# A change to a kernel

A Trainium2 kernel in raw Bass. Each change is traced through the code before it is run; then its result is given, and at the end why.

## The inputs

From the reference program:

~~~python
kernel_name = 'mk_lm_tower_d1_tok_ids768_r4_43e9fb'
~~~

The reference program's inputs, by name, type and shape:

~~~text
x: int32 [64, 128]
L0_tok_weight: float32 [50257, 192]
L0_attn_gate1: float32 []
L0_attn_in_proj_w: float32 [1030, 192]
L0_attn_conv_w: float32 [640, 4]
L0_attn_conv_b: float32 [640]
L0_attn_dt_bias: float32 [6]
L0_attn_A_log: float32 [6]
L0_attn_D: float32 [6]
L0_attn_norm_w: float32 [384]
L0_attn_out_proj_w: float32 [192, 384]
L0_ffn_Wsc: float32 [192, 4]
L0_ffn_bsc: float32 [4]
L0_ffn_W1c: float32 [4, 192, 768]
L0_ffn_b1c: float32 [4, 768]
L0_ffn_W2c: float32 [4, 768, 192]
L0_ffn_b2c: float32 [4, 192]
L0_ffn_Wsu: float32 [192, 4]
L0_ffn_bsu: float32 [4]
L0_ffn_W1u: float32 [4, 192, 768]
L0_ffn_b1u: float32 [4, 768]
L0_ffn_W2u: float32 [4, 768, 192]
L0_ffn_b2u: float32 [4, 192]
~~~

## The kernel

This version passes the check below. Parts that the changes do not touch are left out, as marked.

~~~python
from contextlib import ExitStack
import concourse.bass as bass
# ... lines 3 to 8 stand in the diff
ds = bass.ds
P = 128
SEQS, L = 64, 128
NT = SEQS * L
D = 192
DB = D - P
GS = 4
NG = SEQS // GS
# ... lines 17 to 22 left out
F = 768
FC = F // P
FH = F // 2
NE = 4
CAP = NT // NE
LIST = NT
# ... lines 29 to 36 stand in the diff
CREDIT = 1
MAGIC = 12582912.0
QMAX, QEPS, LNEPS = 127.0, 1e-8, 1e-5
NO_SLOT = 40000.0
STEPS = dict(quant=4, clip=4, tap=10, dt0=1, soft=12, ssd=4, h1=2, pick1=2, pick2=11, find=6)
def wait(eng, sem, value):
    if not (isinstance(value, int) and value <= 0):
        eng.wait_ge(sem, value)
def wait_apart(eng, sem, value, marks):
    if not (isinstance(value, int) and value <= 0):
        eng.wait_ge(sem, value)
        if not isinstance(value, int):
            eng.sem_inc(marks, 1)
class Chain:
    def __init__(self, eng, sem, turn, steps):
        self.eng, self.sem, self.base, self.steps, self.n = eng, sem, turn * steps, steps, 0
    def __call__(self, ins, marks=None):
        self.n += 1
        ins.then_inc(self.sem, 1)
        if marks is None:
            self.eng.wait_ge(self.sem, self.base + self.n)
        else:
            wait_apart(self.eng, self.sem, self.base + self.n, marks)
# ... lines 60 to 74 left out
def build(nc, A, out):
    with ExitStack() as ctx:
        def sb(name, shape, dt=F32, c=ctx):
            return c.enter_context(nc.sbuf_tensor(name, shape, dt))
        def sem(name):
            return ctx.enter_context(nc.semaphore(name))
# ... lines 81 to 83 left out
        list_c = nc.dram_tensor("list_c", [NLIST, 1], I32, kind="Internal").ap()
        list_u = nc.dram_tensor("list_u", [NLIST, 1], I32, kind="Internal").ap()
        out_rows = out.rearrange("b l c -> (b l) c")
        ident = sb("ident", [P, P])
        ones = sb("ones", [P, P])
        le = sb("le", [P, P])
        lt = sb("lt", [P, P])
# ... lines 91 to 95 left out
        xids = sb("xids", [P, SEQS + GS], I32)
        w4 = sb("w4", [P, NE])
        conf = sb("conf", [P, SEQS])
        ohc = sb("ohc", [P, SEQS, NE])
# ... lines 100 to 115 stand in the diff
        cw, cb = sb("cw", [P, XT, TAPS], c=a), sb("cb", [P, XT], c=a)
        wo = sb("wo", [P, ZT, D], c=a)
        nw, dskip = sb("nw", [P, ZT], c=a), sb("dskip", [P, ZT], c=a)
        dtb, nega = sb("dtb", [P, HEADS], c=a), sb("nega", [P, HEADS], c=a)
# ... lines 120 to 148 left out
        oh = sb("oh", [P, GS, 2, NE], c=a)
        m8, e8, s8 = (sb(n, [P, GS, 2], c=a) for n in ("m8", "e8", "s8"))
        dst = sb("dst", [P, GS, NE], c=a)
        dest = sb("dest", [P, GS], c=a)
# ... lines 153 to 161 stand in the diff
        zero = sb("zero", [P, SEQS])
        drop = sb("drop", [P, SEQS])
        slotf = sb("slotf", [P, SEQS])
        slot4, tok4 = sb("slot4", [P, 2, GS], I32), sb("tok4", [P, 2, GS], I32)
# ... lines 166 to 177 stand in the diff
        s_idx = sem("gather_index")
        s_gath = [sem(f"gathered{p}") for p in range(2)]
        s_ve, s_rstd, s_xn, s_hx = sem("var1"), sem("rstd1_s"), sem("xn_s"), sem("hx_s")
        s_tr1, s_xt = sem("transposed1"), sem("xt_s")
        s_mm, s_ci, s_cv, s_xbc, s_z = sem("projected"), sem("conv_started"), sem("conv_done"), sem("xbc_s"), sem("z_s")
        s_zc = sem("z_copied")
        s_nm2, s_nr2 = sem("mean_times_rstd"), sem("shift2_s")
        s_dtp, s_dab, s_u, s_dt = sem("dt_projected"), sem("dt_abs"), sem("dt_exp"), sem("dt_s")
        s_sl, s_sg, s_e, s_cx, s_xd, s_m, s_yp, s_yd, s_y2 = (sem(n) for n in (
            "seg_left", "seg_sums", "decays", "cb_and_x", "xd_s", "mixed", "y_product", "y_read", "y_gated"))
        s_sq, s_sqa, s_ssq, s_ms, s_rs, s_o, s_h1, s_ve2, s_rstd2, s_xn2 = (sem(n) for n in (
            "y_squared", "y_squares_added", "y_sums", "mean_square", "rms", "out_product", "h1_s", "var2", "rstd2_s", "xn2_s"))
        s_tr2, s_x2t, s_rt, s_d, s_el, s_oh, s_pf, s_dest = (sem(n) for n in (
            "transposed2", "x2t_s", "routers", "logits", "router_exp", "one_hot", "prefixes", "dest_s"))
        s_st = [sem(f"stored{p}") for p in range(2)]
        s_sc = [sem(f"listed{p}") for p in range(2)]
        c_pool, c_sqa = sem("pool_chain"), sem("chain_squares")
        ch = {n: sem(f"chain_{n}") for n in STEPS}
        s_cmp, s_cnt, s_tab, s_slot = sem("compared"), sem("counted"), sem("tiles_listed"), sem("slots_found")
        s_s4 = sem("slot_copied")
# ... lines 198 to 236 stand in the diff
            eng.dma_start(b2_[:, :], b2).then_inc(done, 16)
        def experts_sp(sp, m):
            sp.wait_ge(s_tab, m + 1)
            if m == 0:
                sp.wait_ge(s_fill, 48)
                for p in range(2):
                    sp.wait_ge(s_sc[p], 64 * (NG // 2))
# ... lines 244 to 254 stand in the diff
            for dst_, src in (
                (xids[:, 0:SEQS], A["x_t"]), (win_a[:, :], A["w_in"][0:P, :]), (win_b[:, :], A["w_in"][P:D, :]),
                (cw[:, :, :], A["conv_w"].rearrange("(m p) k -> p m k", p=P)),
                (cb[:, :], A["conv_b"]),
# ... lines 259 to 263 left out
            ):
                sp.dma_start(dst_, src).then_inc(s_wa, 16)
            sp.wait_ge(s_const, 1)
# ... lines 267 to 273 stand in the diff
                    sp.wait_ge(s_xn2, g + 1)
                    sp.dma_start(hr_by_seq[:, ds(GS * g, GS), :], hr[:, (u + 1) % 2, :, :]).then_inc(s_st[(u + 1) % 2], 16)
            pipeline(sp, body)
# ... lines 277 to 279 left out
        def _(pool):
            chain = [0]
            def link(ins):
                chain[0] += 1
                ins.then_inc(c_pool, 1)
                pool.wait_ge(c_pool, chain[0])
# ... lines 286 to 298 left out
            for s_ in (s_oh, s_el, s_dest, s_scd, *s_st):
                pool.sem_inc(s_, CREDIT)
# ... lines 301 to 303 left out
            def gather(g, u):
                p = u % 2
                wait_apart(pool, s_ve, g - 1, marks_pool)
                nc.gpsimd.tensor_copy(gidx[:, p, :], xids[:, ds(GS * g, GS)]).then_inc(s_idx, 1)
                wait_apart(pool, s_idx, g + 1, marks_pool)
                for j in range(GS):
                    nc.gpsimd.indirect_dma_start(
                        out=gath[:, p, j, :], out_offset=None, in_=A["table"][:, :],
                        in_offset=bass.IndirectOffsetOnAxis(ap=gidx[:, p, j:j + 1], axis=0)).then_inc(s_gath[p], 16)
            def body(i, u):
                g1, g2, g3, g4, g5 = stages(i, u)
                def seg_left(g, p, j):
                    wait_apart(pool, s_dt, g + 1, marks_pool)
                    wait_apart(pool, s_sg, GS * g + j - 1, marks_pool)
# ... lines 318 to 320 left out
                def gate_y(j):
# ... lines 322 to 324 left out
                    if j == 0:
                        wait_apart(pool, s_z, g3 + 1, marks_pool)
                        wait_apart(pool, s_zc, ZT * (g3 + 1), marks_pool)
                    wait_apart(pool, s_yd, GS * g3 + j + 1, marks_pool)
# ... lines 329 to 337 left out
                if g4 is not None:
                    wait_apart(pool, s_ms, g4 + 1, marks_pool)
# ... lines 340 to 342 left out
                if g1 is not None:
                    wait_apart(pool, s_ve, g1 + 1, marks_pool)
                    nc.gpsimd.tensor_tensor(rstd1[:, u % 2, :], ve1[:, u % 2, :], neghalf[:, :], ALU.pow).then_inc(s_rstd, 1)
                    wait_apart(pool, s_rstd, g1 + 1, marks_pool)
                    wait_apart(pool, s_tr1, 2 * g1, marks_pool)
# ... lines 348 to 354 left out
                if g1 is not None:
                    wait_apart(pool, s_xn, g1 + 1, marks_pool)
                    wait_apart(pool, s_h1, 2 * (g1 - 3), marks_pool)
# ... lines 358 to 361 left out
                if g4 is not None:
                    wait_apart(pool, s_ve2, g4 + 1, marks_pool)
                    nc.gpsimd.tensor_tensor(rstd2[:, :], ve2[:, :], neghalf[:, :], ALU.pow).then_inc(s_rstd2, 1)
                    wait_apart(pool, s_rstd2, g4 + 1, marks_pool)
                    nc.gpsimd.tensor_tensor(nm2[:, :], mv2[:, :, 0], rstd2[:, :], ALU.mult).then_inc(s_nm2, 1)
                    wait_apart(pool, s_nm2, g4 + 1, marks_pool)
# ... lines 368 to 371 left out
                if g5 is not None:
                    p = u % 2
                    wait_apart(pool, s_dest, CREDIT + g5 + 1, marks_pool)
                    for j in range(GS):
                        nc.gpsimd.indirect_dma_start(
                            out=list_c[:, :], out_offset=bass.IndirectOffsetOnAxis(ap=desti[:, p, j:j + 1], axis=0),
                            in_=toki[:, p, j:j + 1], in_offset=None).then_inc(s_sc[p], 16)
                if g5 is not None:
                    wait_apart(pool, s_sc[u % 2], 64 * (earlier(i, u, 4) + 1), marks_pool)
                    pool.sem_inc(s_scd, 1)
            gather(0, 0)
            wait_apart(pool, s_fill, 48, marks_pool)
            pipeline(pool, body)
            def list_dropped(i, p):
                wait_apart(pool, s_su[p], 64 * i, marks_pool)
                g = 2 * i + p
                nc.gpsimd.tensor_copy(slot4[:, p, :], slot_u[:, ds(GS * g, GS)])
                nc.gpsimd.tensor_copy(tok4[:, p, :], tok[:, ds(GS * g, GS)]).then_inc(s_s4, 1)
                wait_apart(pool, s_s4, g + 1, marks_pool)
                for j in range(GS):
                    nc.gpsimd.indirect_dma_start(
                        out=list_u[:, :], out_offset=bass.IndirectOffsetOnAxis(ap=slot4[:, p, j:j + 1], axis=0),
                        in_=tok4[:, p, j:j + 1], in_offset=None,
# ... lines 395 to 441 stand in the diff
        def _(act):
            act.wait_ge(s_wa, n_wa)
            nc.scalar.activation(nega[:, :], nega[:, :], ACT.Exp).then_inc(s_pe_, 1)
            nc.scalar.activation(gate[:, :], gate[:, :], ACT.Exp, scale=-1.0).then_inc(s_sig, 1)
            def body(i, u):
# ... lines 447 to 455 left out
                def start(m):
# ... lines 457 to 465 left out
                    elif m == XT:
                        nc.scalar.copy(zs[:, p, m - XT, :], mm[m % 2][:, :]).then_inc(s_zc, 1)
                    else:
                        nc.scalar.activation(zs[:, p, m - XT, :], mm[m % 2][:, :], ACT.Silu).then_inc(s_zc, 1)
# ... lines 470 to 477 left out
                def from_tp(g, k, half):
                    rows = (P, DB)[half]
                    if g is None:
                        return
                    if k == 2:
                        act.wait_ge(s_tr2, 2 * g + half + 1)
                        wait(act, s_rt, g)
                        nc.scalar.copy((x2t_a, x2t_b)[half][:, :], tp[0:rows, :]).then_inc(s_x2t, 1)
                    else:
                        act.wait_ge(s_tr1, 2 * g + half + 1)
                        wait(act, s_mm, (XT + ZT) * (g - 1))
                        nc.scalar.copy((xt_a, xt_b)[half][:, u % 2, :], tp[0:rows, :]).then_inc(s_xt, 1)
# ... lines 490 to 518 left out
                if g4 is not None:
                    p = (u + 1) % 2
                    act.wait_ge(s_nr2, g4 + 1)
                    for j in range(GS):
                        last = nc.scalar.activation(hr[:, p, j, D:2 * D], hr[:, p, j, 0:D], ACT.Identity,
                                                    bias=nm2[:, j:j + 1], scale=rstd2[:, j:j + 1])
# ... lines 525 to 545 stand in the diff
            mmul = nc.tensor.matmul
            pe.wait_ge(s_const, 1)
            pe.wait_ge(s_wa, n_wa)
            pe.wait_ge(s_prep, 1)
            def body(i, u):
# ... lines 551 to 622 left out
                def out_product(q):
                    if g4 is None:
                        return
                    wait(pe, s_h1, 2 * g4 + q)
                    if q == 0:
                        pe.wait_ge(s_ms, g4 + 1)
                        wait(pe, s_d, g4)
                    for j in range(2):
                        for c in range(ZT):
                            last = mmul(misc[:, OUTC + j * D:OUTC + (j + 1) * D],
                                        ybuf[:, (u + 1) % 2, c, (2 * q + j) * L:(2 * q + j + 1) * L],
                                        wo[:, c, :], start=(c == 0), stop=(c == ZT - 1))
                    last.then_inc(s_o, 1)
                def to_tp(g, k, half):
                    if g is None:
                        return
                    rows, c0 = (P, DB)[half], half * P
# ... lines 640 to 647 left out
                    else:
                        wait_apart(pe, (s_xt, s_x2t)[k - 1], 2 * g + 1, marks_pe)
# ... lines 650 to 667 left out
                def prefixes():
# ... lines 669 to 674 left out
                    mmul(misc[:, PFC:PFC + GS * NE], ones[:, :], acc[:, 0:GS, :], start=False, stop=True).then_inc(s_pf, 1)
# ... lines 676 to 702 left out
                to_tp(g1, 1, 1)
                prefixes()
                y(3)
# ... lines 706 to 782 stand in the diff
            v = nc.vector
            ts, tt, stt = v.tensor_scalar, v.tensor_tensor, v.scalar_tensor_tensor
            n_setup = [0]
            def link(ins):
                n_setup[0] += 1
                ins.then_inc(c_setup, 1)
                dve.wait_ge(c_setup, n_setup[0])
# ... lines 790 to 794 left out
            ts(nega[:, :], nega[:, :], -1.0, None, ALU.mult).then_inc(s_prep, 1)
# ... lines 796 to 817 left out
            def body(i, u):
# ... lines 819 to 965 left out
                def places():
# ... lines 967 to 977 left out
                    v.tensor_copy(toki[:, p, :], tok[:, ds(GS * g5, GS)]).then_inc(s_dest, 1)
# ... lines 979 to 1008 left out
            def link(ins):
                nf[0] += 1
                ins.then_inc(c_find, 1)
                dve.wait_ge(c_find, nf[0])
            dve.wait_ge(s_dest, CREDIT + NG)
# ... lines 1014 to 1049 stand in the diff
            link(v.memset(thr[:, :], 0.0))
            by_e = lambda t_: t_[:, :, :].rearrange("p b e -> p e b")
            confb = conf[:, :].unsqueeze(1).broadcast_to([P, NE, SEQS])
# ... lines 1053 to 1062 stand in the diff
                link(v.tensor_reduce(tot[:, :], counts, AX.X, ALU.add))
                link(ts(tot[:, :], tot[:, :], float(CAP), None, ALU.is_ge))
                link(tt(tot[:, :], tot[:, :], step[:, :], ALU.mult))
                link(tt(thr[:, :], thr[:, :], tot[:, :], ALU.add))
# ... lines 1067 to 1088 stand in the diff
                link(ts(tmp[:, :, :], tmp[:, :, :], -1.0, 1.0, ALU.mult, ALU.add))
                link(tt(tmp[:, :, :], tmp[:, :, :], by_e(ohc), ALU.mult))
                link(v.tensor_reduce(drop[:, :], tmp[:, :, :].rearrange("p e b -> p b e"), AX.X, ALU.add))
                link(tt(cmp_[:, :, :], by_e(ohu), drop[:, :].unsqueeze(1).broadcast_to([P, NE, SEQS]), ALU.mult))
                for e in range(NE):
# ... lines 1094 to 1140 stand in the diff
    import numpy as np
    import concourse.bacc as bacc
# ... lines 1143 to 1148 stand in the diff
        "d_skip": np.repeat(np.asarray(L0_attn_D), HD).reshape(ZT, P).T, "norm_w": np.asarray(L0_attn_norm_w).reshape(ZT, P).T,
        "gate": rows(L0_attn_gate1), "w_out": np.asarray(L0_attn_out_proj_w).T,
# ... lines 1151 to 1162 stand in the diff
    for name in _INS:
        arrays[f"in_{name}_dram"] = np.ascontiguousarray(a[name])
        args[name] = nc.dram_tensor(f"in_{name}_dram", arrays[f"in_{name}_dram"].shape,
                                    mybir.dt.from_np(arrays[f"in_{name}_dram"].dtype), kind="ExternalInput").ap()
# ... lines 1167 to 1170 left out
~~~

## The check

Each version is built for the chip and then run in the instruction-level simulator with its race detector on. The run must end, and the outputs must be finite and agree with the reference within bounds. A version can fail by a data race, a semaphore race, a deadlock, NaN or inf, wrong values, a read of memory that it has not written, or a refusal by the build. The simulator fills memory that was never written with NaN and refuses most reads of bytes that still belong to an earlier tile.

## Change 1, to the kernel above

~~~diff
--- before.py
+++ after.py
@@ -3,6 +3,7 @@
 from concourse import mybir
 F32 = mybir.dt.float32
 I32 = mybir.dt.int32
+BF16 = mybir.dt.bfloat16
 ALU = mybir.AluOpType
 ACT = mybir.ActivationFunctionType
 AX = mybir.AxisListType
@@ -29,8 +30,9 @@
 NLIST = NE * LIST + P
 DUMMY = NT
 UT = 4
-CT = (NT // P + NE - 1 + UT - 1) // UT * UT
-DT_ = ((NT - CAP) // P + NE - 1 + UT - 1) // UT * UT
+TL = UT * P
+TT = (NT // TL + NE, (NT - CAP) // TL + NE)
+TS = NT // TL
 BITS = 28
 SEARCH = BITS // UT
 LISTING = SEARCH + 2
@@ -100,16 +102,16 @@
         ohu = sb("ohu", [P, SEQS, NE])
         acc = sb("acc", [P, GS + 1, NE])
         w1a = sb("w1a", [P, NE * F])
-        w1b = sb("w1b", [DB + 1, NE * F])
+        w1b = sb("w1b", [P, NE * FH])
         w2s = sb("w2s", [P, NE * FC * D])
-        b2s = sb("b2s", [1, NE * D])
-        tile_c = sb("tile_c", [1, 2, CT], I32)
-        tile_u = sb("tile_u", [1, 2, DT_], I32)
-        turns_u = sb("turns_u", [1, 1], I32)
+        b1s, b2s = sb("b1s", [P, NE * FC]), sb("b2s", [P, NE * D])
+        turn_of = [sb(f"turn_of{m}", [1, 2, TT[m]], I32) for m in range(2)]
+        turns_e = [sb(f"turns_e{m}", [1, 2, NE], I32) for m in range(2)]
+        turns_n = [sb(f"turns_n{m}", [1, 1], I32) for m in range(2)]
         lst = sb("lst", [1, 4, NE])
-        trow = sb("trow", [1, 4, CT])
+        trow = sb("trow", [1, 4, TT[0]])
         slot_u = sb("slot_u", [P, SEQS], I32)
-        iota = sb("iota", [1, CT])
+        iota = sb("iota", [1, TT[0]])
         base_e = sb("base_e", [1, NE])
         a = ctx.enter_context(ExitStack())
         win_a, win_b = sb("win_a", [P, PROJ], c=a), sb("win_b", [DB, PROJ], c=a)
@@ -153,9 +155,9 @@
         desti, toki = sb("desti", [P, 2, GS], I32, c=a), sb("toki", [P, 2, GS], I32, c=a)
         a.close()
         w1a_u = sb("w1a_u", [P, NE * F])
-        w1b_u = sb("w1b_u", [DB + 1, NE * F])
+        w1b_u = sb("w1b_u", [P, NE * FH])
         w2s_u = sb("w2s_u", [P, NE * FC * D])
-        b2s_u = sb("b2s_u", [1, NE * D])
+        b1s_u, b2s_u = sb("b1s_u", [P, NE * FC]), sb("b2s_u", [P, NE * D])
         key, cmp_, eqk = sb("key", [P, NE, SEQS]), sb("cmp_", [P, NE, SEQS]), sb("eqk", [P, NE, SEQS])
         scn, tmp = sb("scn", [P, NE, SEQS]), sb("tmp", [P, NE, SEQS])
         thr, cand, tot, step, need = (sb(n, [P, NE]) for n in ("thr", "cand", "tot", "step", "need"))
@@ -166,12 +168,14 @@
         ids = sb("ids", [P, UT, 1], I32)
         xg = sb("xg", [P, UT, 2 * D])
         og = sb("og", [P, UT, D])
-        fx_a, fx_b = sb("fx_a", [P, 2, P]), sb("fx_b", [DB + 1, 2, P])
-        hg = sb("hg", [P, 2, F])
+        fx_a, fx_b = sb("fx_a", [P, 2, P]), sb("fx_b", [P, 2, P])
+        NC = NE * SEQS + NE
+        cnt_a, cnt_b, ones_b, lt_b = (sb(n, [P, w], BF16) for n, w in (("cnt_a", NC), ("cnt_b", NC), ("ones_b", P), ("lt_b", P)))
         ht = sb("ht", [P, 2, F])
         osb = sb("osb", [P, UT, D])
         tp, mm0, mm1, sg0, sg1, cx, yb, misc = (bank(n) for n in ("tp", "mm0", "mm1", "sg0", "sg1", "cx", "yb", "misc"))
         mm = [mm0, mm1]
+        hid, outp = ((mm0, mm1), (sg0, sg1)), (cx, yb)
         DTC, SQC, RTC, PFC, OUTC = 0, 32, 64, 96, 128
         s_wa, s_wc, s_wu, s_fill = sem("weights_a"), sem("weights_c"), sem("weights_u"), sem("lists_filled")
         s_const, s_prep, s_pe_, s_sig = sem("constants"), sem("prepared"), sem("exp_a_log"), sem("exp_gate")
@@ -198,39 +202,37 @@
         s_scd = sem("listed")
         s_su = [sem(f"listed_u{p}") for p in range(2)]
         s_dts, s_free, s_keys = sem("dt_values"), sem("stage_a_done"), sem("search_begun")
-        marks_dve, marks_pe, marks_pool = sem("marks_dve"), sem("marks_pe"), sem("marks_pool")
+        marks_dve, marks_pe, marks_pool, marks_act, marks_sp = (
+            sem(f"marks_{n}") for n in ("dve", "pe", "pool", "act", "sp"))
         c_setup, c_find = sem("chain_setup"), sem("chain_lists")
         block = ctx.enter_context(nc.Block())
         hr_by_seq = hr_dram[0:NT, :].rearrange("(b l) c -> l b c", l=L)
         n_wa = 16 * 17
-        fm2 = sem("tile_out_product")
-        f_id = [sem(f"tile_ids{u}") for u in range(UT)]
-        f_g = [sem(f"tile_gathered{u}") for u in range(UT)]
-        f_s = [sem(f"tile_scattered{u}") for u in range(UT)]
-        f_t, f_x, f_m1, f_ge, f_h, f_ht, f_o = (sem(n) for n in (
-            "tile_transposed", "tile_x", "tile_hidden_product", "tile_gelu", "tile_hidden_transposed", "tile_hidden", "tile_out"))
-        TURNS = [CT // UT, DT_ // UT]
-        T0 = [0, CT]
-        I0 = [0, CT // UT]
+        n_w = 16 * (5 + NE)
+        def of_both(name):
+            return [sem(f"{name}{m}") for m in range(2)]
+        f_t, f_x, f_m1, f_ge, f_m2, f_r, f_o = (of_both(n) for n in (
+            "tile_transposed", "tile_x", "tile_hidden_product", "tile_gelu", "tile_out_product", "tile_rest", "tile_out"))
+        f_id, f_g, f_s = ([[sem(f"{n}{m}_{u}") for u in range(UT)] for m in range(2)]
+                          for n in ("tile_ids", "tile_gathered", "tile_scattered"))
+        s_first = sem("first_mixture_done")
         def turn(i, body):
             for u in range(UT):
                 body(i, u, i * UT + u)
-        def turns(eng, m, body):
-            turn(0, body)
-            if m == 0:
-                with eng.Fori(1, TURNS[0]) as i:
-                    turn(i, body)
-                return TURNS[0]
-            n = eng.value_load(turns_u[0:1, 0:1], min_val=1, max_val=TURNS[1])
-            with eng.Fori(1, TURNS[1]) as i:
+        def turns(eng, m, body, start=1):
+            n = 1 + eng.value_load(turns_n[m][0:1, 0:1], min_val=0, max_val=TT[m] - 1)
+            with eng.Fori(start, TT[m]) as i:
                 with eng.If(i < n):
                     turn(i, body)
             return n
         def load_experts(eng, to, names, done):
-            w1a_, w1b_, w2_, b2_ = to
-            w1, w2, b2 = (A[n] for n in names)
+            w1a_, w1b_, w2_, b1_, b2_ = to
+            w1, w2, b1, b2 = (A[n] for n in names)
             eng.dma_start(w1a_[:, :].rearrange("p (e f) -> p e f", e=NE), w1[:, 0:P, :].rearrange("e p f -> p e f")).then_inc(done, 16)
-            eng.dma_start(w1b_[:, :].rearrange("p (e f) -> p e f", e=NE), w1[:, P:D + 1, :].rearrange("e p f -> p e f")).then_inc(done, 16)
+            for n in range(2):
+                eng.dma_start(w1b_[n * DB:(n + 1) * DB, :].rearrange("p (e f) -> p e f", e=NE),
+                              w1[:, P:D, n * FH:(n + 1) * FH].rearrange("e p f -> p e f")).then_inc(done, 16)
+            eng.dma_start(b1_[:, :], b1).then_inc(done, 16)
             for e in range(NE):
                 eng.dma_start(w2_[:, e * FC * D:(e + 1) * FC * D].rearrange("p (c n) -> p c n", c=FC),
                              w2[e].rearrange("(c p) n -> p c n", p=P)).then_inc(done, 16)
@@ -244,11 +246,13 @@
             else:
                 for p in range(2):
                     sp.wait_ge(s_su[p], 64 * (NG // 2))
-            lists, table, n = ((list_c, tile_c, CT), (list_u, tile_u, DT_))[m]
+                sp.wait_ge(s_first, 1)
+            lists = (list_c, list_u)[m]
             def body(i, u, t):
-                wait(sp, f_s[u], 16 * (I0[m] + i))
-                row = sp.value_load(table[0:1, 0, ds(t, 1)], min_val=0, max_val=NLIST - P)
-                sp.dma_start(ids[:, u, :], lists[ds(row, P), :]).then_inc(f_id[u], 16)
+                row = sp.value_load(turn_of[m][0:1, 0, ds(i, 1)], min_val=0, max_val=NLIST - TL)
+                wait_apart(sp, f_s[m][u], 16 * i, marks_sp)
+                sp.dma_start(ids[:, u, :], lists[ds(row + u * P, P), :]).then_inc(f_id[m][u], 16)
+            turn(0, body)
             turns(sp, m, body)
         @block.sync
         def _(sp):
@@ -267,7 +271,7 @@
             for lst_ in (list_c, list_u):
                 sp.dma_start(lst_.rearrange("(p n) o -> p (n o)", p=P), fill[:, :]).then_inc(s_fill, 16)
             sp.dma_start(hr_dram[NT:NT + P, :], zrow[:, :]).then_inc(s_fill, 16)
-            load_experts(sp, (w1a, w1b, w2s, b2s), ("w1c", "w2c", "b2c"), s_wc)
+            load_experts(sp, (w1a, w1b, w2s, b1s, b2s), ("w1c", "w2c", "b1c", "b2c"), s_wc)
             def body(i, u):
                 g = stages(i, u)[3]
                 if g is not None:
@@ -395,47 +399,51 @@
                         bounds_check=NE * LIST - 1, oob_is_err=False).then_inc(s_su[p], 16)
             def experts(m):
                 def gather_tile(i, u, t):
-                    wait_apart(pool, f_id[u], 16 * (I0[m] + i + 1), marks_pool)
+                    wait_apart(pool, f_id[m][u], 16 * (i + 1), marks_pool)
                     nc.gpsimd.indirect_dma_start(
                         out=xg[:, u, :], out_offset=None, in_=hr_dram[:, :],
-                        in_offset=bass.IndirectOffsetOnAxis(ap=ids[:, u, :], axis=0)).then_inc(f_g[u], 16)
+                        in_offset=bass.IndirectOffsetOnAxis(ap=ids[:, u, :], axis=0)).then_inc(f_g[m][u], 16)
                     if m == 1:
                         nc.gpsimd.indirect_dma_start(
                             out=og[:, u, :], out_offset=None, in_=out_rows,
                             in_offset=bass.IndirectOffsetOnAxis(ap=ids[:, u, :], axis=0),
-                            bounds_check=NT - 1, oob_is_err=False).then_inc(f_g[u], 16)
+                            bounds_check=NT - 1, oob_is_err=False).then_inc(f_g[m][u], 16)
                 def scatter_tile(u, t):
-                    wait_apart(pool, f_o, T0[m] + t + 1, marks_pool)
+                    wait_apart(pool, f_o[m], t + 1, marks_pool)
                     nc.gpsimd.indirect_dma_start(
                         out=out_rows, out_offset=bass.IndirectOffsetOnAxis(ap=ids[:, u, :], axis=0),
-                        in_=osb[:, u, :], in_offset=None, bounds_check=NT - 1, oob_is_err=False).then_inc(f_s[u], 16)
+                        in_=osb[:, u, :], in_offset=None, bounds_check=NT - 1, oob_is_err=False).then_inc(f_s[m][u], 16)
                 def body(i, u, t):
                     gather_tile(i, u, t)
                     if not (isinstance(t, int) and t < 2):
                         scatter_tile((u - 2) % UT, t - 2)
+                def listing_turn(i):
+                    for u in range(UT):
+                        body(i, u, i * UT + u)
+                        if u % 2:
+                            list_dropped(i - LISTING, u // 2)
+                turn(0, body)
                 if m == 0:
-                    turn(0, body)
                     with pool.Fori(1, LISTING) as i:
                         turn(i, body)
-                    def listing_turn(i):
-                        for u in range(UT):
-                            body(i, u, i * UT + u)
-                            if u % 2:
-                                list_dropped(i - LISTING, u // 2)
                     wait_apart(pool, s_slot, 1, marks_pool)
                     listing_turn(LISTING)
-                    with pool.Fori(LISTING + 1, TURNS[0]) as i:
+                    with pool.Fori(LISTING + 1, TS) as i:
                         listing_turn(i)
-                    n = TURNS[0]
+                    n = turns(pool, m, body, TS)
+                    for g in range(TS - LISTING, NG // 2):
+                        for p in range(2):
+                            list_dropped(g, p)
                 else:
-                    n = turns(pool, 1, body)
+                    n = turns(pool, m, body)
                 for u in (UT - 2, UT - 1):
                     scatter_tile(u, (n - 1) * UT + u)
                 for u in range(UT):
-                    wait_apart(pool, f_s[u], 16 * (I0[m] + n), marks_pool)
+                    wait_apart(pool, f_s[m][u], 16 * n, marks_pool)
             for p in range(2):
                 wait_apart(pool, s_st[p], CREDIT + 16 * (NG // 2), marks_pool)
             experts(0)
+            pool.sem_inc(s_first, 1)
             pool.wait_ge(s_tab, 2)
             experts(1)
         @block.scalar
@@ -525,21 +533,42 @@
                     last.then_inc(s_xn2, 1)
             pipeline(act, body)
             def experts(m):
-                def body(i, u, t):
-                    T = T0[m] + t
-                    act.wait_ge(f_t, T + 1)
-                    wait(act, f_m1, 2 * (T - 1))
+                b1_ = (b1s, b1s_u)[m]
+                def copy_x(T, u):
+                    act.wait_ge(f_t[m], T + 1)
+                    wait(act, f_m1[m], T - 1)
                     nc.scalar.copy(fx_a[:, u % 2, :], tp[:, 0:P])
-                    nc.scalar.copy(fx_b[0:DB, u % 2, :], tp[0:DB, P:2 * P]).then_inc(f_x, 1)
-                    wait(act, f_h, 2 * (T - 1))
-                    for n, b in enumerate((mm0, mm1)):
-                        act.wait_ge(f_m1, 2 * T + n + 1)
-                        nc.scalar.activation(hg[:, u % 2, n * FH:(n + 1) * FH], b[:, 0:FH], ACT.Gelu).then_inc(f_ge, 1)
-                turns(act, m, body)
+                    for n in range(2):
+                        last = nc.scalar.copy(fx_b[n * DB:(n + 1) * DB, u % 2, :], tp[0:DB, P:2 * P])
+                    last.then_inc(f_x[m], 1)
+                def gelus(T, u, e):
+                    wait(act, f_m2[m], T - 1)
+                    wait_apart(act, f_m1[m], T + 1, marks_act)
+                    for k in range(FC):
+                        c = k % 3
+                        last = nc.scalar.activation(ht[:, u % 2, k * P:(k + 1) * P], hid[u % 2][k // 3][:, c * P:(c + 1) * P],
+                                                    ACT.Gelu, bias=b1_[:, ds(e * FC + k, 1)])
+                    last.then_inc(f_ge[m], 1)
+                def whole_turn(i):
+                    e = act.value_load(turn_of[m][0:1, 1, ds(i, 1)], min_val=0, max_val=NE - 1)
+                    copy_x(UT * i, 0)
+                    for u in range(UT):
+                        if u < UT - 1:
+                            copy_x(UT * i + u + 1, u + 1)
+                        gelus(UT * i + u, u, e)
+                whole_turn(0)
+                n = 1 + act.value_load(turns_n[m][0:1, 0:1], min_val=0, max_val=TT[m] - 1)
+                with act.Fori(1, TT[m]) as i:
+                    with act.If(i < n):
+                        whole_turn(i)
             act.wait_ge(s_free, 1)
-            load_experts(act, (w1a_u, w1b_u, w2s_u, b2s_u), ("w1u", "w2u", "b2u"), s_wu)
+            load_experts(act, (w1a_u, w1b_u, w2s_u, b1s_u, b2s_u), ("w1u", "w2u", "b1u", "b2u"), s_wu)
+            act.wait_ge(s_tab, 1)
+            act.wait_ge(s_wc, n_w)
             experts(0)
+            act.wait_ge(s_wu, n_w)
             act.wait_ge(s_tab, 2)
+            act.wait_ge(s_first, 1)
             experts(1)
         @block.tensor
         def _(pe):
@@ -706,77 +735,63 @@
             pipeline(pe, body)
             pe.wait_ge(s_cmp, 1)
             mmul(yb[:, 0:NE], ones[:, :], acc[:, 0, :], start=True, stop=True).then_inc(s_cnt, 1)
-            def count(pairs, k):
-                pe.wait_ge(s_cmp, k)
-                for n, (l_, r_) in enumerate(pairs):
-                    last = mmul(misc[:, 0:NE * SEQS], l_, r_, start=(n == 0), stop=(n == len(pairs) - 1))
-                last.then_inc(s_cnt, 1)
             def experts(m):
-                table = (tile_c, tile_u)[m]
-                w1a_, w1b_, w2_, b2_ = ((w1a, w1b, w2s, b2s), (w1a_u, w1b_u, w2s_u, b2s_u))[m]
-                def hidden_transposed(T, u):
-                    for n in range(2):
-                        pe.wait_ge(f_ge, 2 * T + n + 1)
-                        wait(pe, f_ht, 2 * (T - 1) + n + 1)
-                        for c in range(3):
-                            last = nc.tensor.transpose((sg0, sg1)[n][:, c * P:(c + 1) * P],
-                                                       hg[:, u % 2, (3 * n + c) * P:(3 * n + c + 1) * P], ident[:, :])
-                        last.then_inc(f_h, 1)
-                def out_product(t, u):
-                    T = T0[m] + t
-                    e = pe.value_load(table[0:1, 1, ds(t, 1)], min_val=0, max_val=NE - 1)
-                    pe.wait_ge(f_ht, 2 * T + 2)
-                    wait(pe, f_o, T)
-                    for c in range(FC):
-                        mmul(cx[:, 0:D], ht[:, u % 2, c * P:(c + 1) * P], w2_[:, ds(e * (FC * D) + c * D, D)],
-                             start=(c == 0), stop=False)
-                    mmul(cx[:, 0:D], ones[0:1, :], b2_[:, ds(e * D, D)], start=False, stop=True).then_inc(fm2, 1)
-                def body(i, u, t):
-                    T = T0[m] + t
-                    first = isinstance(t, int) and t == 0
-                    pe.wait_ge(f_g[u], (16 * (i + 1)) if m == 0 else 16 * I0[1] + 32 * (i + 1))
-                    wait(pe, f_x, T)
+                w1a_, w1b_, w2_ = ((w1a, w1b, w2s), (w1a_u, w1b_u, w2s_u))[m]
+                def transpose_x(i, u, T):
+                    pe.wait_ge(f_g[m][u], 16 * (m + 1) * (i + 1))
+                    wait(pe, f_x[m], T)
                     nc.tensor.transpose(tp[:, 0:P], xg[:, u, D:D + P], ident[:, :])
-                    nc.tensor.transpose(tp[0:DB, P:2 * P], xg[:, u, D + P:2 * D], ident[:, :]).then_inc(f_t, 1)
-                    if not first:
-                        hidden_transposed(T - 1, u - 1)
-                    e = pe.value_load(table[0:1, 1, ds(t, 1)], min_val=0, max_val=NE - 1)
-                    pe.wait_ge(f_x, T + 1)
-                    for n in range(2):
-                        wait(pe, f_ge, 2 * (T - 1) + n + 1)
-                        mmul(mm[n][:, 0:FH], fx_a[:, u % 2, :], w1a_[:, ds(e * F + n * FH, FH)], start=True, stop=False)
-                        mmul(mm[n][:, 0:FH], fx_b[:, u % 2, :], w1b_[:, ds(e * F + n * FH, FH)],
-                             start=False, stop=True).then_inc(f_m1, 1)
-                    if not first:
-                        out_product(t - 1, u - 1)
-                def search(i, u, t):
-                    body(i, u, t)
-                    count([(ones[:, :], cmp_[:, :, :])], t + 2)
-                def ranks(i, u, t):
-                    body(i, u, t)
-                    if u:
-                        count([[(ones[:, :], cmp_[:, :, :])],
-                               [(lt[:, :], eqk[:, :, :]), (ones[:, :], scn[:, :, :])],
-                               [(lt[:, :], cmp_[:, :, :]), (ones[:, :], scn[:, :, :])]][u - 1], BITS + 2 + u)
-                    if u == UT - 1:
-                        mmul(yb[:, 0:NE], ones[:, :], tot[:, :], start=True, stop=True).then_inc(s_cnt, 1)
-                if m == 0:
-                    turn(0, search)
-                    with pe.Fori(1, SEARCH) as i:
-                        turn(i, search)
-                    turn(SEARCH, ranks)
-                    with pe.Fori(SEARCH + 1, TURNS[0]) as i:
-                        turn(i, body)
-                    n = TURNS[0]
-                else:
-                    n = turns(pe, 1, body)
-                hidden_transposed(T0[m] + n * UT - 1, UT - 1)
-                out_product(n * UT - 1, UT - 1)
-            pe.wait_ge(s_wc, 16 * 7)
+                    nc.tensor.transpose(tp[0:DB, P:2 * P], xg[:, u, D + P:2 * D], ident[:, :]).then_inc(f_t[m], 1)
+                def hidden_product(T, u, e):
+                    pe.wait_ge(f_x[m], T + 1)
+                    wait(pe, f_ge[m], T - 1)
+                    for c in range(3):
+                        for n in range(2):
+                            mmul(hid[u % 2][n][:, c * P:(c + 1) * P], w1a_[:, e * F + (3 * n + c) * P:e * F + (3 * n + c + 1) * P],
+                                 fx_a[:, u % 2, :], start=True, stop=False)
+                        for n in range(2):
+                            r = slice(n * DB, (n + 1) * DB)
+                            last = mmul(hid[u % 2][n][:, c * P:(c + 1) * P], w1b_[r, e * FH + c * P:e * FH + (c + 1) * P],
+                                        fx_b[r, u % 2, :], start=False, stop=True)
+                    last.then_inc(f_m1[m], 1)
+                def out_product(T, u, e):
+                    pe.wait_ge(f_ge[m], T + 1)
+                    wait(pe, f_o[m], T - 1)
+                    for k in range(FC):
+                        last = mmul(outp[u % 2][:, 0:D], ht[:, u % 2, k * P:(k + 1) * P],
+                                    w2_[:, (e * FC + k) * D:(e * FC + k + 1) * D], start=(k == 0), stop=(k == FC - 1))
+                    last.then_inc(f_m2[m], 1)
+                def count(T):
+                    pe.wait_ge(s_cmp, T + 2)
+                    mmul(misc[:, 0:NC], ones_b[:, :], cnt_a[:, :], start=True, stop=False)
+                    mmul(misc[:, 0:NC], lt_b[:, :], cnt_b[:, :], start=False, stop=True).then_inc(s_cnt, 1)
+                def whole_turn(i, e):
+                    T = UT * i
+                    transpose_x(i, 0, T)
+                    for u in range(UT):
+                        if u < UT - 1:
+                            transpose_x(i, u + 1, T + u + 1)
+                        hidden_product(T + u, u, e)
+                        if u:
+                            out_product(T + u - 1, u - 1, e)
+                            if m == 0:
+                                count(T + u - 1)
+                    out_product(T + UT - 1, UT - 1, e)
+                    if m == 0:
+                        count(T + UT - 1)
+                whole_turn(0, 0)
+                for e in range(NE):
+                    n = pe.value_load(turns_e[m][0:1, 0, e:e + 1], min_val=0, max_val=TT[m])
+                    first = 0 if e == 0 else 1 + pe.value_load(turns_e[m][0:1, 1, e:e + 1], min_val=0, max_val=TT[m])
+                    with pe.Fori(1 if e == 0 else 0, NT // TL if m == 0 else TT[1] - NE) as i:
+                        with pe.If(i < n):
+                            whole_turn(i + first, e)
+            pe.wait_ge(s_wc, n_w)
             pe.wait_ge(s_keys, 1)
             experts(0)
             pe.wait_ge(s_tab, 2)
-            pe.wait_ge(s_wu, 16 * 7)
+            pe.wait_ge(s_wu, n_w)
+            pe.wait_ge(s_first, 1)
             experts(1)
         @block.vector
         def _(dve):
@@ -1014,36 +1029,39 @@
             dve.sem_inc(s_cmp, 1)
             link(v.tensor_copy(trow[:, 0, :], iota[:, :]))
             dve.wait_ge(s_cnt, 1)
-            def tile_table(table, n, counts):
+            def turn_table(m, counts):
                 link(tt(lst[:, 0, :], counts, base_e[:, :], ALU.subtract))
-                link(ts(lst[:, 1, :], lst[:, 0, :], float(P - 1), 1.0 / P, ALU.add, ALU.mult))
-                link(ts(lst[:, 1, :], lst[:, 1, :], 0.5 - 0.5 / P, MAGIC, ALU.subtract, ALU.add))
+                link(ts(lst[:, 1, :], lst[:, 0, :], float(TL - 1), 1.0 / TL, ALU.add, ALU.mult))
+                link(ts(lst[:, 1, :], lst[:, 1, :], 0.5 - 0.5 / TL, MAGIC, ALU.subtract, ALU.add))
                 link(ts(lst[:, 1, :], lst[:, 1, :], MAGIC, None, ALU.subtract))
+                link(ts(lst[:, 1, 0:1], lst[:, 1, 0:1], 1.0, None, ALU.max))
                 link(v.tensor_copy(lst[:, 2, 0:1], lst[:, 1, 0:1]))
                 for e in range(1, NE):
                     link(tt(lst[:, 2, e:e + 1], lst[:, 2, e - 1:e], lst[:, 1, e:e + 1], ALU.add))
-                link(ts(lst[:, 3, :], lst[:, 1, :], -float(P), float(LIST), ALU.mult, ALU.add))
-                r = trow[:, :, 0:n]
-                link(ts(r[:, 1, :], r[:, 0, :], float(P), None, ALU.mult))
+                link(ts(lst[:, 3, :], lst[:, 1, :], -float(TL), float(LIST), ALU.mult, ALU.add))
+                r = trow[:, :, 0:TT[m]]
+                link(ts(r[:, 1, :], r[:, 0, :], float(TL), None, ALU.mult))
                 link(v.memset(r[:, 2, :], 0.0))
                 for e in range(NE - 1):
                     link(ts(r[:, 3, :], r[:, 0, :], lst[:, 2, e:e + 1], None, ALU.is_ge))
-                    link(tt(r[:, 2, :], r[:, 2, :], r[:, 3, :], ALU.add))
+                    tt(r[:, 2, :], r[:, 2, :], r[:, 3, :], ALU.add)
                     link(stt(out=r[:, 1, :], in0=r[:, 3, :], scalar=lst[:, 3, e:e + 1], in1=r[:, 1, :],
                              op0=ALU.mult, op1=ALU.add))
-                link(ts(lst[:, 3, 0:1], lst[:, 2, NE - 1:NE], 0.5 * (UT - 1), 1.0 / UT, ALU.add, ALU.mult))
-                link(ts(lst[:, 3, 0:1], lst[:, 3, 0:1], MAGIC, MAGIC, ALU.add, ALU.subtract))
-                link(ts(lst[:, 3, 0:1], lst[:, 3, 0:1], 1.0, None, ALU.max))
-                v.tensor_copy(turns_u[:, :], lst[:, 3, 0:1])
-                v.tensor_copy(table[:, 0, :], r[:, 1, :])
-                v.tensor_copy(table[:, 1, :], r[:, 2, :]).then_inc(s_tab, 1)
-            tile_table(tile_c, CT, yb[0:1, 0:NE])
+                v.tensor_copy(turn_of[m][:, 0, :], r[:, 1, :])
+                v.tensor_copy(turn_of[m][:, 1, :], r[:, 2, :])
+                v.tensor_copy(turns_e[m][:, 0, :], lst[:, 1, :])
+                stt(out=turns_e[m][:, 1, :], in0=lst[:, 2, :], scalar=-1.0, in1=lst[:, 1, :], op0=ALU.add, op1=ALU.subtract)
+                ts(turns_n[m][:, :], lst[:, 2, NE - 1:NE], -1.0, None, ALU.add).then_inc(s_tab, 1)
+            turn_table(0, yb[0:1, 0:NE])
             for p in range(2):
                 dve.wait_ge(s_st[p], CREDIT + 16 * (NG // 2))
                 dve.wait_ge(s_sc[p], 64 * (NG // 2))
             dve.wait_ge(s_gath[0], 64 * (NG // 2 + 1))
             dve.sem_inc(s_free, 1)
-            v.memset(fx_b[DB:DB + 1, :, :], 1.0)
+            v.memset(cnt_a[:, :], 0.0)
+            v.memset(cnt_b[:, :], 0.0)
+            v.memset(ones_b[:, :], 1.0)
+            v.tensor_copy(lt_b[:, :], lt[:, :])
             v.memset(zero[:, :], 0.0)
             v.memset(og[:, :, :], 0.0)
             link(v.memset(step[:, :], 1.0))
@@ -1053,10 +1071,11 @@
             eb = lambda t_: t_[:, :].unsqueeze(2).broadcast_to([P, NE, SEQS])
             link(tt(key[:, :, :], by_e(ohc), confb, ALU.mult))
             link(stt(out=key[:, :, :], in0=by_e(ohc), scalar=1.0, in1=key[:, :, :], op0=ALU.subtract, op1=ALU.add))
+            cnt = lambda t_: t_[:, 0:NE * SEQS].rearrange("p (e b) -> p e b", e=NE)
+            counts = cnt(misc)
             link(tt(cand[:, :], thr[:, :], step[:, :], ALU.add))
-            tt(cmp_[:, :, :], key[:, :, :], eb(cand), ALU.is_ge).then_inc(s_cmp, 1)
+            tt(cnt(cnt_a), key[:, :, :], eb(cand), ALU.is_ge).then_inc(s_cmp, 1)
             dve.sem_inc(s_keys, 1)
-            counts = misc[:, 0:NE * SEQS].rearrange("p (e b) -> p e b", e=NE)
             def search(t):
                 link = Chain(dve, ch["find"], t, STEPS["find"])
                 dve.wait_ge(s_cnt, t + 2)
@@ -1067,22 +1086,24 @@
                 link(ts(step[:, :], step[:, :], 0.5, None, ALU.mult))
                 link(tt(cand[:, :], thr[:, :], step[:, :], ALU.add))
                 link.end()
-                tt(cmp_[:, :, :], key[:, :, :], eb(cand), ALU.is_ge).then_inc(s_cmp, 1)
+                tt(cnt(cnt_a), key[:, :, :], eb(cand), ALU.is_ge).then_inc(s_cmp, 1)
             def above():
-                dve.wait_ge(s_cmp, BITS + 2)
-                tt(cmp_[:, :, :], key[:, :, :], eb(thr), ALU.is_gt).then_inc(s_cmp, 1)
+                dve.wait_ge(s_cnt, BITS + 2)
+                tt(cmp_[:, :, :], key[:, :, :], eb(thr), ALU.is_gt)
                 link(tt(eqk[:, :, :], key[:, :, :], eb(thr), ALU.is_equal))
+                v.tensor_copy(cnt(cnt_a), cmp_[:, :, :]).then_inc(s_cmp, 1)
             def at_threshold():
-                dve.wait_ge(s_cnt, BITS + 2)
+                dve.wait_ge(s_cnt, BITS + 3)
                 link(v.tensor_reduce(tot[:, :], counts, AX.X, ALU.add))
                 link(ts(need[:, :], tot[:, :], -1.0, float(CAP), ALU.mult, ALU.add))
                 for e in range(NE):
                     last = v.tensor_tensor_scan(out=scn[:, e, :], data0=eqk[:, e, :], data1=zero[:, :], initial=0.0,
                                                 op0=ALU.add, op1=ALU.add)
                 link(last)
-                tt(scn[:, :, :], scn[:, :, :], eqk[:, :, :], ALU.subtract).then_inc(s_cmp, 1)
+                v.tensor_copy(cnt(cnt_b), eqk[:, :, :])
+                tt(cnt(cnt_a), scn[:, :, :], eqk[:, :, :], ALU.subtract).then_inc(s_cmp, 1)
             def dropped():
-                dve.wait_ge(s_cnt, BITS + 3)
+                dve.wait_ge(s_cnt, BITS + 4)
                 link(tt(tmp[:, :, :], counts, eb(need), ALU.is_lt))
                 link(tt(tmp[:, :, :], tmp[:, :, :], eqk[:, :, :], ALU.mult))
                 link(tt(tmp[:, :, :], tmp[:, :, :], cmp_[:, :, :], ALU.add))
@@ -1094,47 +1115,54 @@
                     last = v.tensor_tensor_scan(out=scn[:, e, :], data0=cmp_[:, e, :], data1=zero[:, :],
                                                 initial=float(e * LIST // P), op0=ALU.add, op1=ALU.add)
                 link(last)
-                link(v.tensor_copy(tot[:, :], scn[:, :, SEQS - 1]))
-                tt(scn[:, :, :], scn[:, :, :], cmp_[:, :, :], ALU.subtract).then_inc(s_cmp, 1)
+                v.tensor_copy(cnt_a[:, NE * SEQS:NC], scn[:, :, SEQS - 1])
+                v.tensor_copy(cnt(cnt_b), cmp_[:, :, :])
+                tt(cnt(cnt_a), scn[:, :, :], cmp_[:, :, :], ALU.subtract).then_inc(s_cmp, 1)
             def slots():
-                dve.wait_ge(s_cnt, BITS + 4)
+                dve.wait_ge(s_cnt, BITS + 5)
                 link(tt(tmp[:, :, :], counts, cmp_[:, :, :], ALU.mult))
                 link(v.tensor_reduce(slotf[:, :], tmp[:, :, :].rearrange("p e b -> p b e"), AX.X, ALU.add))
                 link(ts(drop[:, :], drop[:, :], -NO_SLOT, NO_SLOT, ALU.mult, ALU.add))
                 link(tt(slotf[:, :], slotf[:, :], drop[:, :], ALU.add))
                 v.tensor_copy(slot_u[:, :], slotf[:, :]).then_inc(s_slot, 1)
-                dve.wait_ge(s_cnt, BITS + 5)
-                tile_table(tile_u, DT_, yb[0:1, 0:NE])
+                turn_table(1, misc[0:1, NE * SEQS:NC])
+                dve.sem_inc(s_cmp, 1)
             def experts(m):
-                def body(i, u, t, between=None):
-                    T = T0[m] + t
-                    wait(dve, fm2, T - 1)
-                    for n, b in enumerate((sg0, sg1)):
-                        dve.wait_ge(f_h, 2 * T + n + 1)
-                        v.tensor_copy(ht[:, u % 2, n * FH:(n + 1) * FH], b[:, 0:FH]).then_inc(f_ht, 1)
-                    if between is not None:
-                        between()
-                    dve.wait_ge(fm2, T + 1)
+                b2_ = (b2s, b2s_u)[m]
+                def body(i, u, t):
                     rest = xg[:, u, 0:D] if m == 0 else og[:, u, :]
-                    tt(osb[:, u, :], cx[:, 0:D], rest, ALU.add).then_inc(f_o, 1)
+                    e = dve.value_load(turn_of[m][0:1, 1, ds(i, 1)], min_val=0, max_val=NE - 1)
+                    dve.wait_ge(f_g[m][u], 16 * (m + 1) * (i + 1))
+                    tt(osb[:, u, :], rest, b2_[:, ds(e * D, D)], ALU.add).then_inc(f_r[m], 1)
+                    dve.wait_ge(f_r[m], t + 1)
+                    dve.wait_ge(f_m2[m], t + 1)
+                    tt(osb[:, u, :], outp[u % 2][:, 0:D], osb[:, u, :], ALU.add).then_inc(f_o[m], 1)
                 def searching(i, u, t):
-                    body(i, u, t, lambda: search(t))
+                    body(i, u, t)
+                    search(t)
                 def ranking(i, u, t):
-                    body(i, u, t, (above, at_threshold, dropped, slots)[u])
+                    body(i, u, t)
+                    (above, at_threshold, dropped, slots)[u]()
+                def passing(i, u, t):
+                    body(i, u, t)
+                    dve.sem_inc(s_cmp, 1)
                 if m == 0:
                     turn(0, searching)
                     with dve.Fori(1, SEARCH) as i:
                         turn(i, searching)
                     turn(SEARCH, ranking)
-                    with dve.Fori(SEARCH + 1, TURNS[0]) as i:
-                        turn(i, body)
+                    turns(dve, m, passing, SEARCH + 1)
                 else:
-                    dve.wait_ge(s_tab, 2)
-                    turns(dve, 1, body)
+                    turn(0, body)
+                    turns(dve, m, body)
+            dve.wait_ge(s_wc, n_w)
             experts(0)
+            dve.wait_ge(s_tab, 2)
+            dve.wait_ge(s_wu, n_w)
+            dve.wait_ge(s_first, 1)
             experts(1)
 _INS = ["x_t", "table", "w_in", "conv_w", "conv_b", "dt_bias", "a_log", "d_skip", "norm_w", "gate", "w_out",
-        "w_route", "b_route", "w4", "iota", "base_e", "w1c", "w2c", "b2c", "w1u", "w2u", "b2u"]
+        "w_route", "b_route", "w4", "iota", "base_e", "w1c", "w2c", "b1c", "b2c", "w1u", "w2u", "b1u", "b2u"]
 def kernel(x, L0_tok_weight, L0_attn_gate1, L0_attn_in_proj_w, L0_attn_conv_w, L0_attn_conv_b, L0_attn_dt_bias,
            L0_attn_A_log, L0_attn_D, L0_attn_norm_w, L0_attn_out_proj_w, L0_ffn_Wsc, L0_ffn_bsc, L0_ffn_W1c, L0_ffn_b1c,
            L0_ffn_W2c, L0_ffn_b2c, L0_ffn_Wsu, L0_ffn_bsu, L0_ffn_W1u, L0_ffn_b1u, L0_ffn_W2u, L0_ffn_b2u):
@@ -1143,6 +1171,8 @@
     from concourse.bass_utils import run_bass_kernel_spmd as run
     def rows(v):
         return np.broadcast_to(np.asarray(v).reshape(1, -1), (P, np.asarray(v).size))
+    def by_part(b):
+        return np.asarray(b).reshape(NE * FC, P).T
     a = {
         "x_t": np.asarray(x).T, "table": L0_tok_weight, "w_in": np.asarray(L0_attn_in_proj_w).T, "conv_w": L0_attn_conv_w,
         "conv_b": np.asarray(L0_attn_conv_b).reshape(XT, P).T, "dt_bias": rows(L0_attn_dt_bias), "a_log": rows(L0_attn_A_log),
@@ -1151,12 +1181,10 @@
         "w_route": np.concatenate([L0_ffn_Wsc, L0_ffn_Wsu], axis=1),
         "b_route": rows(np.concatenate([L0_ffn_bsc, L0_ffn_bsu])),
         "w4": np.broadcast_to(np.arange(NE, 0, -1, dtype=np.float32), (P, NE)),
-        "iota": np.arange(CT, dtype=np.float32).reshape(1, CT),
+        "iota": np.arange(TT[0], dtype=np.float32).reshape(1, TT[0]),
         "base_e": (np.arange(NE) * LIST).astype(np.float32).reshape(1, NE),
-        "w1c": np.concatenate([L0_ffn_W1c, np.asarray(L0_ffn_b1c)[:, None, :]], axis=1), "w2c": L0_ffn_W2c,
-        "b2c": np.asarray(L0_ffn_b2c).reshape(1, -1),
-        "w1u": np.concatenate([L0_ffn_W1u, np.asarray(L0_ffn_b1u)[:, None, :]], axis=1), "w2u": L0_ffn_W2u,
-        "b2u": np.asarray(L0_ffn_b2u).reshape(1, -1),
+        "w1c": L0_ffn_W1c, "w2c": L0_ffn_W2c, "b1c": by_part(L0_ffn_b1c), "b2c": rows(L0_ffn_b2c),
+        "w1u": L0_ffn_W1u, "w2u": L0_ffn_W2u, "b1u": by_part(L0_ffn_b1u), "b2u": rows(L0_ffn_b2u),
     }
     nc = bacc.Bacc("TRN2", target_bir_lowering=False, num_devices=1)
     arrays, args = {}, {}
~~~

### Trace

1. The diff in order. Constants: BF16, `TL`=512, `TT`=(16+4, 12+4)=(20,16), `TS`=16. Buffers: `w1b` becomes [128,1536], `b1s`/`b2s` [P,..], `turn_of`, `turns_e`, `turns_n`; the same for `_u`; `hg` goes; `cnt_a/cnt_b/ones_b/lt_b` come in bf16. PSUM: `hid`=((mm0,mm1),(sg0,sg1)), `outp`=(cx,yb). Semaphores: per-mixture lists, `s_first`, marks. `load_experts`: 9 DMAs. SP ids by turn. Pool: listing inside 16 fixed turns, then counted turns. ACT: Gelu with bias straight into `ht`. PE: per-expert loops and `count` on every tile of mixture 0. DVE: `turn_table`, bf16 counts, `body` with `f_r`, `passing`. Host arrays follow.

2. Space. `w1b` and `w1b_u` drop from 12288 to 6144 bytes per partition each and `hg` gives back 6144. The counters add 2·520+2·256=1552 and `b1s` 96 each. The total falls.

3. Weights. `n_w`=16·(5+4)=144. `load_experts` issues w1a 1, w1b 2, b1 1, w2 4, b2 1 = 9, so 144. New readers: ACT reads `b1s` after `act.wait_ge(s_wc, n_w)`, DVE reads `b2s` after its own `s_wc` wait, and both have `s_wu` for mixture 1. Layout: `by_part` puts hidden chunk e·6+k in column e·FC+k, which `ds(e * FC + k, 1)` reads. Rows 64..127 of `w1b` hold columns 384.. of the same 64 input rows; chunk (n,c) is 3n+c on both halves.

4. Is the row-tiled product safe in PSUM? `fx_b[r]` and `w1b_[r]` share partitions 0–63 or 64–127. The two half-K products target `hid[..][0]` and `hid[..][1]`, different banks; the Trainium skill's PSUM page forbids different row tiles on one bank at once. A start at c=1 clears bits for the bank, but the c=0 group has already ended. Three times 128 columns fit 512. Closed.

5. Turn table by hand. For 512 tokens: (512+511)/512 − 0.5 + 1/1024 = 1.499, rounded to 1; 513 gives 1.501, rounded to 2. `lst[:,1,0]` is at least 1, so turn 0 always belongs to expert 0, as `whole_turn(0, 0)` assumes. The total is at most 19 for m=0 and 15 for m=1, inside 20 and 16. `turns_e[1]` = cum−1−n = preceding−1; adding 1 gives the first turn. For e=0 it is −1 but is never loaded. The PE bound of 16 (12) covers a single expert with 8192 (6144) tokens. Largest row: 16·512+3·8192−512=32256, below `NLIST - TL`=32384.

6. The link was dropped from `tt(r[:, 2, :], ...)`. Can the next trip overwrite `r[:,3]` while it is read, or read `r[:,2]` early? The following `stt` is linked, sits behind it on the Vector queue and touches neither result. The Trainium skill's PSUM page gives the Vector queue as strict FIFO, so the wait on `stt` follows the `tt`. Closed by `link(stt(...))`. `turns_n` carries the `s_tab` increment and is last.

7. Search counters. `s_cmp` is 1 after the first count and 2 after the first compare. `count(T)` waits T+2 and leaves `s_cnt`=T+2; `search(t)` waits t+2 and leaves `s_cmp`=t+3. T=0: 2, 2, 3. T=27: 29, 29, 30. T=28: PE takes 30, `above` waits 30 and leaves 31. T=29: `at_threshold` waits 31, leaves 32. T=30: `dropped` waits 32, leaves 33. T=31: `slots` waits 33, and its `sem_inc` leaves 34. T=32: `count` takes 34, `passing` leaves 35. Every overwrite of `cnt_a`, `cnt_b` follows the `s_cnt` of its last reader, and every rewrite of `misc` follows the `s_cmp` raised after DVE's linked reads, the `turn_table(1, misc...)` read included.

8. Does bf16 lose counts? The largest stored value is 3·64+64=256, exact in bf16; PSUM adds in fp32. Columns 256..259 of `cnt_b` stay 0 from the memset, so `misc[0:1,256:260]` holds the totals with base e·8192, which `base_e` subtracts. All four operands are initialised before `s_cmp` reaches 2, on the same in-order engine.

9. Tile pipeline, first turn. PE: tr0 tr1 hid0 tr2 hid1 out0 tr3 hid2 out1 hid3 out2 out3. ACT: copy0 copy1 gelu0 copy2 gelu1 copy3 gelu2 gelu3. copy2 needs `f_m1`≥1 (hid0). gelu2 needs `f_m2`≥1 (out0), which needs gelu0. tr3 follows out0. hid2 needs `f_ge`≥1. out2 needs `f_o`≥1 from DVE, whose tile 0 needs only out0. `count(1)` needs `search(0)`, which needs `count(0)`. No cycle. A middle turn i=5, T=20 repeats with 20 added; the last turn drains with out and count.

10. Buffer reuse. `xg`, `osb`, `ids` of slot u: SP waits `f_s[m][u]`≥16·i, then ids, gather, `f_g`, and only then does DVE's first `tt` into `osb` run. `f_s` follows `f_o`, which follows both DVE's read of `xg` and PE's transpose. The second `tt` on `osb` waits `f_r`≥t+1, as the Vector page requires for a same-engine read after write. `yb` at T=1 has no `f_o` wait; its earlier reader, `turn_table(0)`, finished before `s_keys`.

11. Table reads by `value_load`. SP and ACT wait `s_tab`; PE has `s_keys`, raised later; DVE has passed later links; Pool has `f_id`, issued after SP's `s_tab`. Mixture 1 has separate tables, plus `s_tab`≥2.

12. Listing on Pool: turns 9..15 handle `list_dropped` 0..6, then `range(7, 8)` handles 7, so `s_su` reaches 512, what SP waits for. `s_slot` is raised in turn 7, whose gathers are issued before turn 9. Total turns are at least 16, so the fixed part never overruns. `s_first` follows all scatters, so mixture 1 starts clean with fresh semaphores.

13. Aliasing with stage A. The counters are written after the same waits that precede `s_free`. `ids` and `xg` move to lower addresses; the stage A buffers under them are in left-out lines. SP waits `s_tab` and all `s_sc`, and Pool waits `s_st`, which order the printed stage A work. A prefetched gather into `gath` is waited for only by DVE; whether it lies there cannot be computed here.

14. Operand legality: the ACT copy from partitions 0–63 to 64–127 covers 64 partitions and starts at 0 and 64; the bias is a pointer operand with a register offset, which the Trainium skill's ScalarE page does not mention.

15. Weighing: no fault is found that every schedule meets. The riskiest accesses are the rewrite of `cnt_a`, closed by `dve.wait_ge(s_cnt, BITS+2)` and its successors, and the early write to `osb`, closed by the `f_g` wait. What remains is the moved addresses and the dynamic bias. The forecast is a pass.

Verdict before the run: it passes the check (chance of passing: 76 in 100).

### Result

The version passed the check.

## Why change 1 passed

A near version failed with a data race:

~~~text
PsumBankConflict: PSUM bank conflict (core 0): Activation READ(mm0) and the earlier PE WRITE(mm0) both use PSUM bank 1, partitions 0-31, and nothing orders them: the earlier instruction is PE instruction #1838 and engine Activation is only synchronized with PE instructions through #1833.
Prior Instruction I-4777 :  PE Matmult out=[dt.float32@mm0_set+256:[[512, 128], [1, 128]]] in=[dt.float32@fx_a_set:[[256, 128], [1, 128]], dt.float32@w1a_set+256:[[3072, 128], [1, 128]]] start_tensor_calc=True stop_tensor_calc=False tile_size=(128, 128) tile_position=(0, 0) 
[cut]
~~~

From that version to this one:

~~~diff
--- before.py
+++ after.py
@@ -537,5 +537,5 @@
                 def copy_x(T, u):
                     act.wait_ge(f_t[m], T + 1)
-                    wait(act, f_m1[m], 3 * (T - 1))
+                    wait(act, f_m1[m], T - 1)
                     nc.scalar.copy(fx_a[:, u % 2, :], tp[:, 0:P])
                     for n in range(2):
@@ -544,10 +544,9 @@
                 def gelus(T, u, e):
                     wait(act, f_m2[m], T - 1)
-                    for c in range(3):
-                        wait_apart(act, f_m1[m], 3 * T + c + 1, marks_act)
-                        for n in range(2):
-                            k = 3 * n + c
-                            last = nc.scalar.activation(ht[:, u % 2, k * P:(k + 1) * P], hid[u % 2][n][:, c * P:(c + 1) * P],
-                                                        ACT.Gelu, bias=b1_[:, ds(e * FC + k, 1)])
+                    wait_apart(act, f_m1[m], T + 1, marks_act)
+                    for k in range(FC):
+                        c = k % 3
+                        last = nc.scalar.activation(ht[:, u % 2, k * P:(k + 1) * P], hid[u % 2][k // 3][:, c * P:(c + 1) * P],
+                                                    ACT.Gelu, bias=b1_[:, ds(e * FC + k, 1)])
                     last.then_inc(f_ge[m], 1)
                 def whole_turn(i):
@@ -755,5 +754,5 @@
                             last = mmul(hid[u % 2][n][:, c * P:(c + 1) * P], w1b_[r, e * FH + c * P:e * FH + (c + 1) * P],
                                         fx_b[r, u % 2, :], start=False, stop=True)
-                        last.then_inc(f_m1[m], 1)
+                    last.then_inc(f_m1[m], 1)
                 def out_product(T, u, e):
                     pe.wait_ge(f_ge[m], T + 1)
~~~

The likeliest break is the new Gelu read of the hidden banks. Three 128-column chunks of one tile share each bank of `hid[u % 2]`, so ScalarE must not read chunk 0 while TensorE still writes chunks 1 and 2.

This version raises `f_m1` once, by `last.then_inc(f_m1[m], 1)` after the c loop, and ScalarE waits `wait_apart(act, f_m1[m], T + 1, marks_act)` before its first read. The other direction is closed too: tile T+2 returns to the same pair and PE first does `wait(pe, f_ge[m], T - 1)`, which there asks for T+1, the Gelus of tile T. Meanwhile tile T+1 goes to the other pair.

The near version raised `f_m1` after every c and read each c at once. Its message names the PE write at `mm0_set+256` with `w1a_set+256`, the start of c=2, n=0 (PE #1838). ScalarE was synchronized only through #1833: with four matmuls per c, likely the end of c=0.

The columns are disjoint, yet the message reports the bank on partitions 0-31. The PSUM page's rule decides: two engines on one bank and quadrant must be ordered, whatever the address. That page measured error status on trn2 for such pairs.

The trace in hindsight. The forecast was right. Step 9 came closest: it has `hid2 needs f_ge≥1`, but never asks whether a Gelu may read a bank while later chunks of its tile are written, and step 15 omits that access from its riskiest.

Step 9, "tile 0 needs only out0": DVE also waits `f_g[m][u]` at 16 and `f_r[m]` at 1. Neither closes a cycle.

Step 6, "touches neither result": the `stt` reads `r[:, 3, :]`; its writing `ts` is linked, so it has landed.

Step 13 rests on left-out lines. The pass leaves no fault from the moved addresses or the register-offset bias in the simulator.

To carry over. When an engine starts reading a PSUM tile chunk by chunk, check whether the chunks share a bank: a semaphore per chunk orders the columns but not the bank, so every write into that bank and quadrant must be ordered before or after the read.
